# A change to a kernel

A Trainium2 kernel in raw Bass. Each change is traced through the code before it is run; then its result is given, and at the end why.

## The inputs

The reference program's inputs, by name, type and shape:

~~~text
x: float32 [4, 2048, 512]
ctx_2048: float32 [4, 77, 1024]
mask_BxS2_if0: int32 [4, 77]
L0_xattn_W_in: float32 [512, 512]
L0_xattn_b_in: float32 [512]
L0_xattn_g_res: float32 [512]
L0_xattn_g_init: float32 [1024]
L0_ffn_clip_x: float32 [1]
L0_ffn_clip_down: float32 [1]
L0_ffn_w_gate: float32 [1408, 512]
L0_ffn_w_up: float32 [1408, 512]
L0_ffn_w_down: float32 [512, 1408]
~~~

## The kernel

This version passes the check below. Parts that the changes do not touch are left out, as marked.

~~~python
import math
from contextlib import ExitStack
import numpy as np
import concourse.bass as bass
from concourse import mybir
F32 = mybir.dt.float32
F16 = mybir.dt.float16
BF16 = mybir.dt.bfloat16
I32 = mybir.dt.int32
ALU = mybir.AluOpType
ACT = mybir.ActivationFunctionType
AX = mybir.AxisListType
P = 128
BATCH, SEQ, D = 4, 2048, 512
DG = 1024
NP = 77
INNER = 1408
TILES = BATCH * SEQ // P
GT = 4
GROUPS = TILES // GT
GTOK = GT * P
KC = D // P
IC = INNER // P
PAIRS = GROUPS // 2
PT = 2 * GT
PARTS = ((0, 4), (4, 8), (8, IC))
LN_EPS, RMS_EPS, EPSILON = 1e-5, 1e-5, 1e-3
QMAX = 127.0
MAGIC = 1.5 * 2.0 ** 23
X_UP = 2.0 ** 11
W_TOP = 256.0
HOT = 2.0 ** 15
TAB_TOP = X_UP * W_TOP / HOT
def at_least(eng, sem, value):
    if not isinstance(value, int) or value > 0:
        eng.wait_ge(sem, value)
def build(nc, x_in, ctx_in, lens_in, w_in, b_in, g_res, g_init, clip_x, clip_down, w_gate, w_up, w_down, out):
    x_v = x_in.rearrange("b s d -> (b s) d").rearrange("(g p j) d -> g p (j d)", g=GROUPS, p=P)
    out_v = out.rearrange("b s d -> (b s) d").rearrange("(g p j) d -> g p (j d)", g=GROUPS, p=P)
    h_dram = nc.dram_tensor("h_spill", [GROUPS, P, IC * GTOK], F32).ap()
    es = ExitStack()
    with es:
        def sb(name, shape, dt):
            return es.enter_context(nc.sbuf_tensor(name, shape, dt))
        def sem(name):
            return es.enter_context(nc.semaphore(name))
# ... lines 47 to 52 left out
        work = sb("work", [P, 44032 // 4], F32)
# ... lines 54 to 57 left out
        def view(lo, n_bytes, dt):
            return work[:, lo // 4:(lo + n_bytes) // 4].bitcast(dt)
# ... lines 60 to 77 left out
        def scratch(lo, n_bytes, dt):
            return xs[:, lo // 4:(lo + n_bytes) // 4].bitcast(dt)
        w_raw = scratch(32768, 8192, F32).rearrange("p (c d) -> p c d", c=KC)
        squares = scratch(32768, 4096, F32)[0:NP, :]
        ctx_s = scratch(40960, 16384, F32)[0:NP, :].rearrange("q (b d) -> q b d", b=BATCH)
# ... lines 83 to 100 left out
        def small(name, n, dt=F32):
            return sb(name, [P, n], dt)
# ... lines 103 to 107 left out
        EARLY = TILES - PT
# ... lines 109 to 136 left out
        NAMES = ("wtop", "wtop_all", "inv_m", "w_up", "tab_up", "down", "clipx", "clipd", "sigx", "sigd",
                 "xsq", "xsq_all", "xmax", "xscale", "xinv", "hmax", "hmax_all", "hscale", "hinv", "tmp", "tmp2")
        def s(name, n=1):
            k = NAMES.index(name)
            return sc[:, k:k + n]
        bank = [es.enter_context(nc.psum_tensor(f"bank{i}", [P, 512], F32)) for i in range(8)]
        psT, psO, psSq = bank[0:2], bank[2:4], bank[4:6]
        psG, psU, psX = bank[0:2], bank[2:4], bank[4:6]
        psF = bank[0:2] + bank[6:8]
        (clips_loaded, cols_loaded, rows_loaded, lens_loaded, gcol_loaded, ctx_loaded, win_loaded, id_made, tri_made, lmat_made,
         pool_step, dve_step, act_step, w_turned, w_taken, lens_ready, ends_done, ctx_var, ctx_std, ctx_normed,
         dep_done, dep_taken, dep_ready, ge_ready, counted, cnt_taken, hot_done, clips_exp, to_reduce, reduced, w_scale_ready,
         whi_done, tabhi_done, tablo_done, sdrow_done, sdrow_taken, scratch_free) = [sem(n) for n in (
            "clips_loaded cols_loaded rows_loaded lens_loaded gcol_loaded ctx_loaded win_loaded id_made tri_made lmat_made "
            "pool_step dve_step act_step w_turned w_taken lens_ready ends_done ctx_var ctx_std ctx_normed "
            "dep_done dep_taken dep_ready ge_ready counted cnt_taken hot_done clips_exp to_reduce reduced w_scale_ready "
            "whi_done tabhi_done tablo_done sdrow_done sdrow_taken scratch_free").split()]
        (gu_loaded, gu_max_done, gu_inv_ready, gu_shifted, gu_nat_ready, gu_turned, dn_loaded, dn_max_done,
         dn_scale_done, dn_inv_ready, gu_scale_done, dn_shifted, dn_nat_ready, dn_turned) = [
            sem(n) for n in (
                "gu_loaded gu_max_done gu_inv_ready gu_shifted gu_nat_ready gu_turned dn_loaded dn_max_done "
                "dn_scale_done dn_inv_ready gu_scale_done dn_shifted dn_nat_ready dn_turned").split()]
        weights_taken = [sem("weights_taken6"), sem("weights_taken7")]
        x_loaded = [sem("x_loaded_even"), sem("x_loaded_odd")]
        (stats_done, aggr_done, var_ready, std_ready, rr_done, norm_ready, xn_done, turned, hi_done, lo_done,
         mm_done, x2_done, mean_done, sq_done, max_done) = [sem(n) for n in (
            "stats_done aggr_done var_ready std_ready rr_done norm_ready xn_done turned hi_done lo_done "
            "mm_done x2_done mean_done sq_done max_done").split()]
        (xvar_ready, xstd_done, first_ready, first_scaled, first_rounded, first_done, xinv_ready, sgu_ready,
         xmax_ready, xroot_done, xscale_ready, v_done, rnd_done, xq_done, xq_turned,
         xqT_done, gate_done, up_done, silu_done, h_done, hmax_done, hrun_done, hscale_ready) = [sem(n) for n in (
            "xvar_ready xstd_done first_ready first_scaled first_rounded first_done xinv_ready sgu_ready "
            "xmax_ready xroot_done xscale_ready v_done rnd_done xq_done xq_turned "
            "xqT_done gate_done up_done silu_done h_done hmax_done hrun_done hscale_ready").split()]
        h_stored = [sem(f"h_stored{p}") for p in range(3)]
        h_loaded = [[sem(f"h_loaded{b}{p}") for p in range(3)] for b in range(2)]
        (hs_first, hr_first, hq_first, hs_done, hr_done, hq_done, part_used, y_summed, y_scaled, y_added,
         y_added_dve) = [sem(n) for n in (
            "hs_first hr_first hq_first hs_done hr_done hq_done part_used y_summed y_scaled y_added "
            "y_added_dve").split()]
        stored = [sem("stored_even"), sem("stored_odd")]
        block = es.enter_context(nc.Block())
        class At:
            def __init__(self, i):
                self.i = i
                self.static = isinstance(i, int)
            def tile(self, off):
                return PT * self.i + off
            def group(self, off):
                return 2 * self.i + off
            def chunk(self, off):
                return 2 * IC * self.i + off
            def col(self, off):
                t = self.tile(off)
                return slice(t, t + 1) if self.static else bass.ds(t, 1)
            def batch(self, off):
                return self.tile(off) // (SEQ // P)
            def loads(self, n):
                return self.i + (n + 1) // 2
            def has(self, off, unit, total):
                return not self.static or 0 <= unit * self.i + off < total
        def gu_chunks(at):
            return 2 if not at.static else max(0, min(2, IC - 2 * at.i))
        def gu_before(at):
            return 2 if not at.static else (gu_chunks(At(at.i - 1)) if at.i else 0)
        def gu_count(at):
            return 4 * at.i if not at.static else min(4 * at.i, 2 * IC)
        def has_dn(at):
            return not at.static or at.i < KC
        def dn_before(at):
            return not at.static or 1 <= at.i <= KC
        def weight_pairs(eng, body):
            body(At(0))
            with eng.Fori(1, KC) as i:
                body(At(i))
            for i in range(KC, PAIRS):
                body(At(i))
        CHUNKS = SEQ // 512
        PIECES = [(b, c) for b in range(BATCH) for c in (*range(CHUNKS), "recurrence")]
        for b, place in ((1, 11), (BATCH - 1, 15)):
            PIECES.remove((b, "recurrence"))
            PIECES.insert(place, (b, "recurrence"))
        FIRST = CHUNKS + 1
        def pieces_of(m):
            return PIECES[FIRST + 2 * m:FIRST + 2 * m + 2]
        def by_dve(at, off, j):
            if not at.static or at.group(off) < GROUPS - 2:
                return False
            return at.group(off) == GROUPS - 1 or j >= 2
        def pieces_h(at, h, p):
            c0, c1 = PARTS[p]
            if at.static and at.group(h) == 0 and p == 0:
                return (0, 1), (1, 2), (2, c1)
            return ((c0, c1),)
        def pairs(eng, body):
            body(At(0))
            with eng.Fori(1, PAIRS - 1) as i:
                body(At(i))
            body(At(PAIRS - 1))
        @block.sync
        def _(sp):
# ... lines 238 to 241 left out
            def load_x(at, h):
                at_least(sp, x_loaded[h], 16 * at.i)
                sp.dma_start(xs[:, bass.ds(at.group(h) * (GT * D), GT * D)],
                             x_v[at.group(h), :, :]).then_inc(x_loaded[h], 16)
# ... lines 246 to 249 left out
            def load_pair(at):
                n = gu_chunks(at)
                if n:
                    at_least(sp, gu_nat_ready, gu_count(at))
                    for w in range(2):
                        rows = w_gu[w][bass.ds(2 * at.i, n), :, :].rearrange("c p d -> p c d")
                        sp.dma_start(raw_gu[:, w * n:(w + 1) * n, :], rows).then_inc(gu_loaded, 16)
                if at.static and at.i == 6:
                    sp.wait_ge(gu_nat_ready, 2 * IC)
                load_x(At(at.i + 1), 0)
                if has_dn(at):
                    at_least(sp, dn_nat_ready, at.i)
                    sp.dma_start(raw_dn, w_dn[at.i, :, :]).then_inc(dn_loaded, 16)
                if at.static and at.i == 5:
                    sp.wait_ge(dn_nat_ready, KC)
                if at.static and at.i == 6:
# ... lines 266 to 268 left out
            load_pair(At(0))
            sp.wait_ge(scratch_free, 1)
            with sp.Fori(1, KC) as i:
                load_pair(At(i))
            for i in range(KC, PAIRS - 1):
                load_pair(At(i))
            def store_h(at):
                for h in range(2):
                    if at.static and at.group(h) == GROUPS - 1:
                        continue
                    for p, (c0, c1) in enumerate(PARTS):
                        sp.wait_ge(h_done, at.chunk(IC * h + c1))
                        sp.dma_start(h_dram[at.group(h), :, c0 * GTOK:c1 * GTOK],
                                     h2[:, c0:c1, :].rearrange("p c n -> p (c n)")).then_inc(h_stored[p], 16)
            pairs(sp, store_h)
            def load_h(group, b):
                for p, (c0, c1) in enumerate(PARTS):
                    yield lambda p=p, c0=c0, c1=c1: sp.dma_start(
                        hin[b][:, c0:c1, :].rearrange("p c n -> p (c n)"),
                        h_dram[group, :, c0 * GTOK:c1 * GTOK]).then_inc(h_loaded[b][p], 16)
# ... lines 289 to 293 left out
            def step(at):
                for h in range(2):
                    if at.has(h + 2, 2, GROUPS):
                        for p, go in enumerate(load_h(at.group(h + 1), h)):
                            sp.wait_ge(hr_done, 3 * at.group(h) + p + 1)
                            go()
                    if at.has(h - 1, 2, GROUPS):
                        store_out(at, h - 1)
            def store_out(at, off):
                if by_dve(at, off, GT - 1):
                    sp.wait_ge(y_added, 4 * GROUPS - 6)
                    sp.wait_ge(y_added_dve, 2)
                else:
                    sp.wait_ge(y_added, 4 * at.group(off) + 4)
                group = GROUPS - 1 if at.static and at.group(off) == 0 else at.group(off - 1)
                sp.dma_start(out_v[group, :, :], xs[:, bass.ds(group * (GT * D), GT * D)]).then_inc(
                    stored[off % 2], 16)
# ... lines 311 to 320 left out
        def _(pool):
# ... lines 322 to 350 left out
            def reduce(n, one, every):
                pool.wait_ge(to_reduce, n)
                nc.gpsimd.partition_all_reduce(s(every), s(one), P, bass.bass_isa.ReduceOp.max).then_inc(reduced, 1)
            reduce(1, "wtop", "wtop_all")
            def integers(at):
                for u in range(2 * gu_chunks(at)):
                    pool.wait_ge(gu_shifted, gu_count(at) + u + 1)
                    if u == 0:
                        at_least(pool, gu_turned, 2 * at.i)
                    nc.gpsimd.tensor_tensor(nat_gu[:, u, :], raw_gu[:, u, :], magic[:, 0:1].to_broadcast([P, D]),
                                            ALU.subtract).then_inc(gu_nat_ready, 1)
                if has_dn(at):
                    pool.wait_ge(dn_shifted, at.i + 1)
                    at_least(pool, dn_turned, 2 * at.i)
                    nc.gpsimd.tensor_tensor(nat_dn, raw_dn, magic[:, 0:1].to_broadcast([P, INNER]), ALU.subtract
                                            ).then_inc(dn_nat_ready, 1)
# ... lines 367 to 369 left out
            def add_y(at):
                for m in range(PT):
                    if by_dve(at, m // GT, m % GT):
                        continue
                    t = TILES - GT + m if at.static and at.group(m // GT) == 0 else at.tile(m - GT)
                    pool.wait_ge(y_scaled, at.tile(m + 1))
                    nc.gpsimd.tensor_tensor(x2[:, t, :], x2[:, t, :], ys[:, m % GT, :], ALU.add).then_inc(y_added, 1)
            pairs(pool, add_y)
        @block.tensor
        def _(pe):
# ... lines 380 to 387 left out
            for k in range(KC):
# ... lines 389 to 391 left out
                last.then_inc(w_turned, 1)
            def piece(b, c):
                n = PIECES.index((b, c))
                ps = bank[6 + n % 2][0:NP, :]
                if n >= 2:
                    b2, c2 = PIECES[n - 2]
                    if c2 == "recurrence":
                        pe.wait_ge(dep_taken, b2 + 1)
                    else:
                        pe.wait_ge(cnt_taken, CHUNKS * b2 + c2 + 1)
                if c == "recurrence":
                    pe.wait_ge(ctx_normed, min(b, 1) + 1)
                    nc.tensor.matmul(ps, lmat_r[:, b, :], ctx_s[:, b, 0:D], start=True, stop=True).then_inc(dep_done, 1)
                else:
                    if c == 0:
                        pe.wait_ge(ge_ready, b + 1)
                    nc.tensor.matmul(ps, ones16, ge[:, b % 2, c * 512:(c + 1) * 512], start=True, stop=True
                                     ).then_inc(counted, 1)
            for c in range(CHUNKS):
                piece(0, c)
            def turn(at, off):
                pe.wait_ge(xn_done, at.tile(off + 1))
                at_least(pe, lo_done, at.tile(off - 1))
                for k in range(KC):
                    last = nc.tensor.transpose(psT[off % 2][:, k * P:(k + 1) * P],
                                               xn[:, off % 2, k * P:(k + 1) * P], id32[:, :])
                last.then_inc(turned, 1)
            def product(at, off):
                z = off % 2
                ps = psO[z][:, :]
                pe.wait_ge(hi_done, at.tile(off + 1))
                at_least(pe, x2_done, at.tile(off - 1))
                for k in range(KC):
                    nc.tensor.matmul(ps, hiT[:, z, k, :], whi[:, k, :], start=(k == 0), stop=False)
                    nc.tensor.matmul(ps, hiT[:, z, k, :], wlo[:, k, :], start=False, stop=False)
                if at.static and at.i == 0 and off == 0:
                    pe.wait_ge(tablo_done, 1)
                one_hot = hot[:, at.group(off // GT), :, off % GT]
                b = at.batch(off)
                nc.tensor.matmul(ps, one_hot, tabhi[:, b, :], start=False, stop=False)
                nc.tensor.matmul(ps, one_hot, tablo[:, b, :], start=False, stop=False)
                pe.wait_ge(lo_done, at.tile(off + 1))
                for k in range(KC):
                    last = nc.tensor.matmul(ps, loT[:, z, k, :], whi[:, k, :], start=False, stop=(k == KC - 1))
                last.then_inc(mm_done, 1)
            def turn_gu(at):
                n = gu_before(at)
                pe.wait_ge(cnt_taken, CHUNKS * BATCH)
                pe.wait_ge(gu_nat_ready, gu_count(at))
                for w in range(2):
                    ps = bank[6 + w][:, :].bitcast(BF16).rearrange("p (c k i) -> p c k i", c=2, k=KC)
                    for c in range(n):
                        for k in range(KC):
                            last = nc.tensor.transpose(ps[:, c, k, :], nat_gu[:, w * n + c, k * P:(k + 1) * P],
                                                       id16[:, :])
                    last.then_inc(gu_turned, 1)
            def turn_dn(at, z):
                if z == 0:
                    pe.wait_ge(dn_nat_ready, at.i)
                pe.wait_ge(weights_taken[z], 2 * at.i - 1)
                ps = bank[6 + z][:, :].bitcast(BF16).rearrange("p (c e) -> p c e", e=P)
                for c in range(8 * z, min(8 * z + 8, IC)):
                    last = nc.tensor.transpose(ps[:, c - 8 * z, :], nat_dn[:, c * P:(c + 1) * P], id16[:, :])
                last.then_inc(dn_turned, 1)
            def phase1(at):
                for m in range(PT):
                    if m == 1 and gu_before(at):
                        turn_gu(at)
                    if m == 3 and dn_before(at):
                        turn_dn(at, 0)
                        turn_dn(at, 1)
                    if at.has(m + 1, PT, TILES):
                        turn(at, m + 1)
                    if at.static and at.i == 0:
                        for b, c in pieces_of(m):
                            piece(b, c)
                    product(at, m)
            pe.wait_ge(w_taken, KC)
            turn(At(0), 0)
            piece(0, "recurrence")
            weight_pairs(pe, phase1)
            pe.wait_ge(lo_done, TILES)
            for z in range(2):
                pe.wait_ge(weights_taken[z], (IC + 1) // 2 + KC)
            for j in range(GT):
                pe.wait_ge(xn_done, TILES + j + 1)
                for k in range(KC):
                    last = nc.tensor.transpose(psF[k][:, j * P:(j + 1) * P], xn[:, j % 2, k * P:(k + 1) * P], id32[:, :])
                last.then_inc(turned, 1)
            def turn_xq(at, goff, jj):
                n = 2 * at.group(goff - 1) + jj
                pe.wait_ge(xq_done, n + 1)
                at_least(pe, xqT_done, n - 1)
                ps = psX[jj][:, :].bitcast(BF16).rearrange("p (j k n) -> p j k n", j=2, k=KC)
                for j in range(2):
                    for k in range(KC):
                        last = nc.tensor.transpose(ps[:, j, k, :], xq[:, 2 * jj + j, k * P:(k + 1) * P], id16[:, :])
                last.then_inc(xq_turned, 1)
            def phase2(at):
                for h in range(2):
                    first = at.static and at.group(h) == 0
                    if not first:
                        pe.wait_ge(xqT_done, 2 * at.group(h - 1) + 2)
# ... lines 495 to 511 left out
            for c in range(KC):
                k = 2 * IC + c
                last = nc.tensor.matmul(bank[4][:, c * P:(c + 1) * P], wscale[:, k:k + 1].to_broadcast([P, P]),
                                        id32[:, :], start=True, stop=True)
            last.then_inc(sdrow_done, 1)
            def phase3(at):
                for h in range(2):
                    if at.static and at.i == 0 and h == 1:
                        pe.wait_ge(sdrow_taken, 1)
                    at_least(pe, y_scaled, at.tile(GT * (h - 1)))
                    for p, (c0, c1) in enumerate(PARTS):
# ... lines 523 to 533 left out
                        if p < 2:
                            last.then_inc(part_used, 1)
            pairs(pe, phase3)
        @block.scalar
        def _(act):
            with nc.allow_non_contiguous_dma(reason="a few hundred numbers"):
                act.dma_start(gi_col[:, :], g_init[0:D].rearrange("(k p) -> p k", p=P)).then_inc(cols_loaded, 16)
                act.dma_start(b_col[:, :], b_in.rearrange("(k p) -> p k", p=P)).then_inc(cols_loaded, 16)
            act.dma_start(s("clipx"), clip_x.rearrange("(o d) -> o d", o=1).to_broadcast([P, 1])).then_inc(clips_loaded, 16)
            act.dma_start(ctx_s, ctx_in.rearrange("b q d -> q b d")).then_inc(ctx_loaded, 16)
            act.dma_start(s("clipd"), clip_down.rearrange("(o d) -> o d", o=1).to_broadcast([P, 1])).then_inc(
                clips_loaded, 16)
            act.dma_start(gi_row, g_init[0:D].rearrange("(o d) -> o d", o=1).to_broadcast([NP, D])).then_inc(
                rows_loaded, 16)
            act.dma_start(b_row, b_in.rearrange("(o d) -> o d", o=1).to_broadcast([NP, D])).then_inc(rows_loaded, 16)
            def square_ctx(b):
                if b:
                    act.wait_ge(act_step, b)
                nc.scalar.activation(squares, ctx_s[:, b, :], ACT.Square,
                                     accum_out=css[0:NP, b:b + 1]).then_inc(act_step, 1)
            def root_ctx(b0, b1):
                act.wait_ge(ctx_var, b0 + 1 if b0 == 0 else 2)
                nc.scalar.activation(css[0:NP, BATCH + b0:BATCH + b1], css[0:NP, BATCH + b0:BATCH + b1], ACT.Sqrt
                                     ).then_inc(ctx_std, 1)
            def count(b, c):
                act.wait_ge(counted, CHUNKS * b + c + 1)
                if b >= 2 and c == 0:
                    act.wait_ge(hot_done, b - 1)
                nc.scalar.activation(cnt[:, b % 2, c * 512:(c + 1) * 512], bank[6 + PIECES.index((b, c)) % 2][0:NP, :],
                                     ACT.Relu, bias=minus_one[0:NP, :]).then_inc(cnt_taken, 1)
            def high_tab(b):
                act.wait_ge(dep_ready, b + 1)
                nc.scalar.activation(tabhi[:, b, :], dep[:, b, :], ACT.Copy, scale=s("tab_up")[0:NP, :]
                                     ).then_inc(tabhi_done, 1)
            def normalise(at, off):
                if off % GT == 0:
                    act.wait_ge(norm_ready, at.group(off // GT) + 1)
                at_least(act, turned, at.tile(off - 1))
                z, g = off % 2, off // GT % 2
                c = GT * g + off % GT
                nc.scalar.activation(xn[:, z, :], x2[:, at.tile(off), :], ACT.Identity, scale=rr[:, c:c + 1],
                                     bias=nm[:, c:c + 1]).then_inc(xn_done, 1)
            def high(at, off):
                act.wait_ge(turned, at.tile(off + 1))
                at_least(act, mm_done, at.tile(off - 1))
                z = off % 2
                nc.scalar.copy(hiT[:, z].rearrange("p k n -> p (k n)"), psT[z][:, :]).then_inc(hi_done, 1)
            def squares2(at, off):
                act.wait_ge(mean_done, at.tile(off + 1))
                at_least(act, max_done, at.tile(off - 1))
                t = at.tile(off)
                nc.scalar.activation(psSq[off % 2][:, :], x2[:, t, :], ACT.Square, bias=nm2[:, at.col(off)],
                                     accum_out=ssq[:, at.col(off)]).then_inc(sq_done, 1)
            def root(at, goff):
                z = goff % 2
                act.wait_ge(var_ready, at.group(goff) + 1)
                nc.scalar.activation(vv[:, GT * z:GT * z + GT], vv[:, GT * z:GT * z + GT], ACT.Sqrt
                                     ).then_inc(std_ready, 1)
            def shift_gu(at, u):
                if u == 0:
                    act.wait_ge(gu_inv_ready, at.i + 1)
                nc.scalar.activation(raw_gu[:, u, :], raw_gu[:, u, :], ACT.Identity, scale=winv[:, u:u + 1],
                                     bias=magic[:, 0:1]).then_inc(gu_shifted, 1)
            def shift_dn(at):
                act.wait_ge(dn_inv_ready, at.i + 1)
                nc.scalar.activation(raw_dn, raw_dn, ACT.Identity, scale=winv[:, 4:5], bias=magic[:, 0:1]
                                     ).then_inc(dn_shifted, 1)
            def take_gu(at, w):
                n = gu_before(at)
                act.wait_ge(gu_turned, 2 * at.i - 1 + w)
                ps = bank[6 + w][:, :].bitcast(BF16).rearrange("p (c k i) -> p k c i", c=2, k=KC)
                to = wguT[:, w, :, bass.ds((at.i - 1) * (2 * P), n * P)].rearrange("p k (c i) -> p k c i", c=n)
                nc.scalar.copy(to, ps[:, :, 0:n, :]).then_inc(weights_taken[w], 1)
            def take_dn(at, z):
                act.wait_ge(dn_turned, 2 * at.i - 1 + z)
                ps = bank[6 + z][:, :].bitcast(BF16).rearrange("p (c e) -> p c e", e=P)
                c0, c1 = 8 * z, min(8 * z + 8, IC)
                nc.scalar.copy(wdT[:, c0:c1, bass.ds((at.i - 1) * P, P)], ps[:, 0:c1 - c0, :]).then_inc(weights_taken[z], 1)
            def phase1(at):
                for m in range(PT):
                    if at.has(m + 1, PT, TILES):
                        high(at, m + 1)
                    if m % GT == 1 and at.has(m // GT + 1, 2, GROUPS):
                        root(at, m // GT + 1)
                    if at.has(m + 2, PT, TILES):
                        normalise(at, m + 2)
                    if m in (1, 2) and gu_before(at):
                        take_gu(at, m - 1)
# ... lines 622 to 626 left out
                    if m == 7 and has_dn(at):
                        shift_dn(at)
                    if at.static and at.i == 0:
                        setup_part(m)
                    if at.static and at.i == PAIRS - 1:
                        if m == 3:
                            act.wait_ge(xvar_ready, 1)
# ... lines 634 to 638 left out
            def normalise_first(j):
                if j == 0:
                    act.wait_ge(first_ready, 1)
                act.wait_ge(turned, TILES + j - 1)
                nc.scalar.activation(xn[:, j % 2, :], x2[:, j, :], ACT.Identity, scale=r2[:, j:j + 1],
                                     bias=bq[:, j:j + 1]).then_inc(xn_done, 1)
            def setup_part(m):
                for b, c in pieces_of(m):
                    if c != "recurrence":
                        count(b, c)
                if m == 0:
                    for b in range(1, BATCH):
                        square_ctx(b)
                if m == 1:
                    root_ctx(1, BATCH)
                for b, when in ((1, 4), (2, 5), (3, 6)):
                    if m == when:
                        high_tab(b)
            for c in range(CHUNKS):
                count(0, c)
            act.wait_ge(clips_loaded, 32)
            nc.scalar.activation(s("sigx", 2), s("clipx", 2), ACT.Exp, scale=-1.0).then_inc(clips_exp, 1)
            root(At(0), 0)
            act.wait_ge(ctx_loaded, 16)
            act.wait_ge(w_turned, KC)
            square_ctx(0)
            normalise(At(0), 0)
            root_ctx(0, 1)
            act.wait_ge(w_scale_ready, 1)
            for k in range(KC):
                nc.scalar.activation(whi[:, k, :], wp[:, k, :], ACT.Copy, scale=s("w_up")).then_inc(whi_done, 1)
            normalise(At(0), 1)
            high(At(0), 0)
            high_tab(0)
            weight_pairs(act, phase1)
            squares2(At(PAIRS), -2)
            squares2(At(PAIRS), -1)
            act.wait_ge(xvar_ready, 2)
            nc.scalar.activation(r2[:, EARLY:], t64[:, EARLY:], ACT.Sqrt).then_inc(xstd_done, 1)
            normalise_first(2)
            normalise_first(3)
            act.wait_ge(xmax_ready, 1)
            nc.scalar.activation(s("xmax"), s("xsq_all"), ACT.Sqrt).then_inc(xroot_done, 1)
# ... lines 682 to 689 left out
            def scale_x(at, goff, j):
                if at.static and at.group(goff) == 1 and j == 0:
                    act.wait_ge(first_rounded, KC)
                    act.wait_ge(xscale_ready, 1)
                at_least(act, rnd_done, 2 * at.group(goff - 1) + j // 2)
                off = GT * goff + j
                nc.scalar.activation(v2[:, j % 2, :], x2[:, at.tile(off), :], ACT.Identity, scale=r2[:, at.col(off)],
                                     bias=bq[:, at.col(off)]).then_inc(v_done, 1)
            def take_xqT(at, goff, jj):
                act.wait_ge(xq_turned, 2 * at.group(goff - 1) + jj + 1)
                ps = psX[jj][:, :].bitcast(BF16).rearrange("p (j k n) -> p j k n", j=2, k=KC)
                to = xqT[:, goff % 2, :, 2 * jj * P:2 * (jj + 1) * P].rearrange("p k (j n) -> p j k n", j=2)
                nc.scalar.copy(to, ps).then_inc(xqT_done, 1)
# ... lines 703 to 717 left out
            def scale_h(at, h):
                for p, (c0, c1) in enumerate(PARTS):
                    if h % 2 or not (at.static and at.group(h) == 0):
                        act.wait_ge(h_loaded[h % 2][p], 16 * at.loads(h))
                    for lo, hi in pieces_h(at, h, p):
                        part = hin[h % 2][:, lo:hi, :].rearrange("p c n -> p (c n)")
                        nc.scalar.activation(part, part, ACT.Identity, scale=s("hinv"), bias=magic[:, 0:1]
                                             ).then_inc(hs_first if hi < c1 else hs_done, 1)
            def phase3(at):
                for h in range(2):
                    if at.has(h + 1, 2, GROUPS):
                        scale_h(at, h + 1)
# ... lines 730 to 732 left out
        def _(dve):
            steps = [0]
            def link(ins):
                steps[0] += 1
                ins.then_inc(dve_step, 1)
                dve.wait_ge(dve_step, steps[0])
# ... lines 739 to 757 left out
            def reached(b):
                if b >= 2:
                    dve.wait_ge(counted, CHUNKS * (b - 1))
                nc.vector.tensor_scalar(ge[:, b % 2, :], iota_t, pos[:, b:b + 1], first[0:NP, b:b + 1],
                                        ALU.is_ge, ALU.mult).then_inc(ge_ready, 1)
# ... lines 763 to 779 left out
            nc.vector.tensor_scalar(s("wtop"), s("wtop"), 1e-30, None, ALU.max).then_inc(to_reduce, 1)
            def var_ctx(b0, b1):
                dve.wait_ge(act_step, b1)
                nc.vector.tensor_scalar(css[0:NP, BATCH + b0:BATCH + b1], css[0:NP, b0:b1], 1.0 / DG, RMS_EPS,
                                        ALU.mult, ALU.add).then_inc(ctx_var, 1)
            def norm_ctx(b0, b1):
                dve.wait_ge(ctx_std, min(b0, 1) + 1)
                dve.wait_ge(lmat_made, 3)
                link(nc.vector.reciprocal(css[0:NP, 2 * BATCH + b0:2 * BATCH + b1], css[0:NP, BATCH + b0:BATCH + b1]))
                for b in range(b0, b1):
                    k = 2 * BATCH + b
                    last = nc.vector.tensor_scalar(lmat_r[:, b, :], lmat, css[0:NP, k:k + 1], None, ALU.mult)
                last.then_inc(ctx_normed, 1)
            def one_hot(b):
                dve.wait_ge(cnt_taken, CHUNKS * (b + 1))
                nc.vector.tensor_scalar(hot_b[:, b, :], cnt[:, b % 2, :], pcol[0:NP, :], HOT,
                                        ALU.is_equal, ALU.mult).then_inc(hot_done, 1)
            def table(b):
                dve.wait_ge(dep_done, b + 1)
                if b == 0:
                    dve.wait_ge(rows_loaded, 32)
                nc.vector.tensor_tensor(dep[:, b, :], bank[6 + PIECES.index((b, "recurrence")) % 2][0:NP, :], gi_row,
                                        ALU.mult).then_inc(dep_taken, 1)
                dve.wait_ge(dep_taken, b + 1)
                nc.vector.tensor_tensor(dep[:, b, :], dep[:, b, :], b_row, ALU.add).then_inc(dep_ready, 1)
            def low_tab(b):
                dve.wait_ge(tabhi_done, b + 1)
                nc.vector.scalar_tensor_tensor(tablo[:, b, :], dep[:, b, :], s("tab_up")[0:NP, :], tabhi[:, b, :],
                                               ALU.mult, ALU.subtract).then_inc(tablo_done, 1)
            def bn(at, off):
                if off % GT == 0:
                    dve.wait_ge(x_loaded[off // GT % 2], 16 * at.loads(off // GT + 1))
                nc.vector.bn_stats(stv[:, off // GT % 2, off % GT, :], x2[:, at.tile(off), :]).then_inc(stats_done, 1)
            def gather(at, goff):
                z = goff % 2
                for j in range(GT):
                    nc.vector.bn_aggr(mvv[:, z, j, :], stv[:, z, j, :]).then_inc(aggr_done, 1)
                dve.wait_ge(aggr_done, at.tile(GT * goff + GT))
                nc.vector.tensor_scalar(vv[:, GT * z:GT * z + GT], mvv[:, z, :, 1], (1.0 + RMS_EPS) / X_UP ** 2,
                                        LN_EPS * RMS_EPS / X_UP ** 2, ALU.mult, ALU.add).then_inc(var_ready, 1)
            def inverse(at, goff):
                z = goff % 2
                c = slice(GT * z, GT * z + GT)
                dve.wait_ge(std_ready, at.group(goff) + 1)
                nc.vector.reciprocal(rr[:, c], vv[:, c]).then_inc(rr_done, 1)
                dve.wait_ge(rr_done, at.group(goff) + 1)
                nc.vector.scalar_tensor_tensor(nm[:, c], mvv[:, z, :, 0], -1.0, rr[:, c], ALU.mult, ALU.mult
                                               ).then_inc(norm_ready, 1)
            def low_part(at, off):
                z = off % 2
                dve.wait_ge(hi_done, at.tile(off + 1))
                at_least(dve, mm_done, at.tile(off - 1))
                nc.vector.tensor_tensor(loT[:, z].rearrange("p k n -> p (k n)"), psT[z][:, :],
                                        hiT[:, z].rearrange("p k n -> p (k n)"), ALU.subtract).then_inc(lo_done, 1)
            def residual(at, off):
                dve.wait_ge(mm_done, at.tile(off + 1))
                t = at.tile(off)
                nc.vector.scalar_tensor_tensor(x2[:, t, :], psO[off % 2][:, :], s("down"), x2[:, t, :], ALU.mult,
                                               ALU.add, accum_out=sum2[:, off % PT:off % PT + 1]).then_inc(x2_done, 1)
            def mean(at, off):
                dve.wait_ge(x2_done, at.tile(off + 1))
                nc.vector.tensor_scalar(nm2[:, at.col(off)], sum2[:, off % PT:off % PT + 1], -1.0 / D, None, ALU.mult
                                        ).then_inc(mean_done, 1)
            def largest(at, off):
                dve.wait_ge(sq_done, at.tile(off + 1))
                nc.vector.tensor_reduce(msq[:, at.col(off)], psSq[off % 2][:, :], AX.X, ALU.max).then_inc(max_done, 1)
            def max_dn(at):
                dve.wait_ge(dn_loaded, 16 * at.i + 16)
                nc.vector.tensor_reduce(wmax[:, 4:5], raw_dn, AX.X, ALU.max, apply_absolute_value=True
                                        ).then_inc(dn_max_done, 1)
            def scale_dn(at):
                dve.wait_ge(dn_max_done, at.i + 1)
                k = 2 * IC + at.i
                col = slice(k, k + 1) if at.static else bass.ds(k, 1)
                nc.vector.tensor_scalar(wmax[:, 4:5], wmax[:, 4:5], 1.0 / QMAX, None, ALU.mult).then_inc(dn_scale_done, 1)
                dve.wait_ge(dn_scale_done, at.i + 1)
                at_least(dve, dn_shifted, at.i)
                nc.vector.reciprocal(winv[:, 4:5], wmax[:, 4:5]).then_inc(dn_inv_ready, 1)
                nc.vector.tensor_copy(wscale[:, col], wmax[:, 4:5])
            def max_gu(at, u):
                if u == 0:
                    dve.wait_ge(gu_loaded, 32 * at.i + 32)
                nc.vector.tensor_reduce(wmax[:, u:u + 1], raw_gu[:, u, :], AX.X, ALU.max, apply_absolute_value=True
                                        ).then_inc(gu_max_done, 1)
            def scale_gu(at):
                n = gu_chunks(at)
                dve.wait_ge(gu_max_done, gu_count(at) + 2 * n)
                nc.vector.tensor_scalar(wmax[:, 0:2 * n], wmax[:, 0:2 * n], 1.0 / QMAX, None, ALU.mult
                                        ).then_inc(gu_scale_done, 1)
                dve.wait_ge(gu_scale_done, at.i + 1)
                at_least(dve, gu_shifted, gu_count(at))
                nc.vector.reciprocal(winv[:, 0:2 * n], wmax[:, 0:2 * n]).then_inc(gu_inv_ready, 1)
                nc.vector.tensor_copy(wsc[:, :, bass.ds(2 * at.i, n)],
                                      wmax[:, 0:2 * n].rearrange("p (w c) -> p w c", w=2))
            def phase1(at):
                for m in range(PT):
# ... lines 876 to 887 left out
                    if m % GT == 0 and group_next:
                        dve.wait_ge(stats_done, at.tile(GT * goff + GT))
# ... lines 890 to 902 left out
                    if m == 6 and has_dn(at):
                        scale_dn(at)
                    if at.static and at.i == 0:
                        setup_part(m)
                    if at.static and at.i == PAIRS - 1 and m == 2:
                        dve.wait_ge(sq_done, EARLY)
                        nc.vector.tensor_scalar(t64[:, 0:EARLY], ssq[:, 0:EARLY], 1.0 / D, LN_EPS, ALU.mult, ALU.add
                                                ).then_inc(xvar_ready, 1)
                    if at.static and at.i == PAIRS - 1 and m == 4:
                        early_norms()
            def newton(root, square, tmp):
                link(nc.vector.reciprocal(tmp, root))
                link(nc.vector.tensor_tensor(tmp, tmp, square, ALU.mult))
                link(nc.vector.tensor_tensor(tmp, tmp, root, ALU.add))
                link(nc.vector.tensor_scalar(root, tmp, 0.5, None, ALU.mult))
            def early_norms():
                e = slice(0, EARLY)
                dve.wait_ge(max_done, EARLY)
                link(nc.vector.reciprocal(tmp64[:, e], t64[:, e]))
                link(nc.vector.tensor_tensor(tmp64[:, e], tmp64[:, e], msq[:, e], ALU.mult))
                link(nc.vector.tensor_reduce(xpart[:, 0:1], tmp64[:, e], AX.X, ALU.max))
                dve.wait_ge(xstd_done, 1)
                newton(r2[:, e], t64[:, e], tmp64[:, e])
                link(nc.vector.reciprocal(r2[:, e], r2[:, e]))
                nc.vector.tensor_tensor(bq[:, 0:GT], nm2[:, 0:GT], r2[:, 0:GT], ALU.mult).then_inc(first_ready, 1)
            def setup_part(m):
                if m == 0:
                    reached(2)
                if m == 1:
                    var_ctx(1, BATCH)
                if m == 2:
                    norm_ctx(1, BATCH)
                    one_hot(1)
                    reached(3)
                if m == 3:
                    table(1)
                if m == 4:
                    low_tab(1)
                    table(2)
                if m == 5:
                    one_hot(2)
                    low_tab(2)
                    table(3)
                if m == 6:
                    low_tab(3)
                if m == 7:
                    one_hot(3)
                    dve.wait_ge(clips_exp, 1)
                    link(nc.vector.tensor_scalar(s("sigx", 2), s("sigx", 2), 1.0, None, ALU.add))
                    link(nc.vector.reciprocal(s("sigx", 2), s("sigx", 2)))
                    nc.vector.tensor_scalar(s("sigx", 2), s("sigx", 2), 1.0 / QMAX, None, ALU.mult).then_inc(
                        scratch_free, 1)
            for j in range(GT):
                bn(At(0), j)
            dve.wait_ge(stats_done, GT)
            gather(At(0), 0)
            dve.wait_ge(reduced, 1)
            link(nc.vector.reciprocal(s("inv_m"), s("wtop_all")))
            nc.vector.tensor_scalar(s("w_up"), s("inv_m"), W_TOP, None, ALU.mult).then_inc(w_scale_ready, 1)
            nc.vector.tensor_scalar(s("down"), s("wtop_all"), 1.0 / (X_UP * W_TOP), None, ALU.mult)
            nc.vector.tensor_scalar(s("tab_up"), s("inv_m"), TAB_TOP, None, ALU.mult).then_inc(w_scale_ready, 1)
            inverse(At(0), 0)
            one_hot(0)
            var_ctx(0, 1)
            norm_ctx(0, 1)
            dve.wait_ge(w_scale_ready, 2)
            for k in range(KC):
                dve.wait_ge(whi_done, k + 1)
                nc.vector.scalar_tensor_tensor(wlo[:, k, :], wp[:, k, :], s("w_up"), whi[:, k, :], ALU.mult,
                                               ALU.subtract)
            table(0)
            low_part(At(0), 0)
            reached(1)
            low_tab(0)
            bn(At(0), GT)
            bn(At(0), GT + 1)
            weight_pairs(dve, phase1)
            end = At(PAIRS)
            residual(end, -1)
            mean(end, -1)
            largest(end, -3)
            largest(end, -2)
            late = slice(EARLY, TILES)
# ... lines 986 to 1006 left out
            for k in range(KC):
                dve.wait_ge(first_scaled, k + 1)
                nc.vector.tensor_scalar(xqT[:, 0, k, :], v2[:, k % 2, :], MAGIC, QMAX, ALU.subtract, ALU.min
                                        ).then_inc(first_rounded, 1)
                dve.wait_ge(first_rounded, k + 1)
                nc.vector.tensor_scalar(xqT[:, 0, k, :], xqT[:, 0, k, :], -QMAX - 1.0, None, ALU.max
                                        ).then_inc(first_done, 1)
            def round_x(at, goff, jj):
                n = 2 * at.group(goff - 1) + jj
                dve.wait_ge(v_done, 2 * n + 2)
                at_least(dve, xq_turned, n - 1)
                part = xq[:, 2 * jj:2 * jj + 2, :]
                nc.vector.tensor_scalar(part, v2, MAGIC, MAGIC, ALU.add, ALU.subtract).then_inc(rnd_done, 1)
                dve.wait_ge(rnd_done, n + 1)
                nc.vector.tensor_scalar(part, part, QMAX, -QMAX - 1.0, ALU.min, ALU.max).then_inc(xq_done, 1)
            def largest_h(at, n):
                dve.wait_ge(h_done, at.chunk(n + 1))
                nc.vector.tensor_reduce(hm[:, n:n + 1], h2[:, n % IC, :], AX.X, ALU.max, apply_absolute_value=True
                                        ).then_inc(hmax_done, 1)
# ... lines 1026 to 1049 left out
            def round_h(at, h):
                for p, (c0, c1) in enumerate(PARTS):
# ... lines 1052 to 1054 left out
                    else:
                        at_least(dve, y_summed, at.tile(GT * h))
# ... lines 1057 to 1071 left out
            def scale_y(at, off):
                for j in range(GT):
                    dve.wait_ge(y_summed, at.tile(GT * off + j + 1))
                    if by_dve(at, off - 1, j):
                        dve.wait_ge(y_added_dve, j - 1)
                    else:
                        at_least(dve, y_added, at.tile(GT * (off - 1) + j + 1))
                    nc.vector.scalar_tensor_tensor(ys[:, j, :], bank[4 * (off % 2) + j][:, :], s("hscale"),
                                                   sdrow, ALU.mult, ALU.mult).then_inc(y_scaled, 1)
                    if by_dve(at, off, j):
                        dve.wait_ge(y_scaled, at.tile(GT * off + j + 1))
                        t = TILES - 2 * GT + j + (0 if at.group(off) == GROUPS - 1 else -GT)
                        nc.vector.tensor_tensor(x2[:, t, :], x2[:, t, :], ys[:, j, :], ALU.add).then_inc(y_added_dve, 1)
            def phase3(at):
                for h in range(2):
                    if at.has(h - 1, 2, GROUPS):
                        scale_y(at, h - 1)
                    if at.has(h + 1, 2, GROUPS):
                        round_h(at, h + 1)
            round_h(At(0), 0)
            dve.wait_ge(sdrow_done, 1)
            nc.vector.tensor_copy(sdrow, bank[4][:, :]).then_inc(sdrow_taken, 1)
            pairs(dve, phase3)
            scale_y(At(PAIRS), -1)
INPUTS = ("x", "ctx_2048", "mask_BxS2_if0", "L0_xattn_W_in", "L0_xattn_b_in", "L0_xattn_g_res", "L0_xattn_g_init",
          "L0_ffn_clip_x", "L0_ffn_clip_down", "L0_ffn_w_gate", "L0_ffn_w_up", "L0_ffn_w_down")
def kernel(**inputs):
# ... lines 1099 to 1104 left out
    for name in INPUTS:
        a = np.ascontiguousarray(inputs[name])
        arrays[name] = a
        args.append(nc.dram_tensor(name, a.shape, mybir.dt.from_np(a.dtype), kind="ExternalInput").ap())
    out = nc.dram_tensor("out", (BATCH, SEQ, D), mybir.dt.float32, kind="ExternalOutput").ap()
# ... lines 1110 to 1113 left out
~~~

## The check

Each version is built for the chip and then run in the instruction-level simulator with its race detector on. The run must end, and the outputs must be finite and agree with the reference within bounds. A version can fail by a data race, a semaphore race, a deadlock, NaN or inf, wrong values, a read of memory that it has not written, or a refusal by the build. The simulator fills memory that was never written with NaN and refuses most reads of bytes that still belong to an earlier tile. The race detector takes semaphore waits and drains, with what follows from them, as order. Queue order serves between TensorE's matmuls and transposes, except in the row-tile case below; on another engine it does not order a compute instruction's write after an earlier compute instruction's read, whatever the distance. It also counts as data races, when nothing orders them, two engines on one PSUM bank and 32-partition quadrant, reads included; two matmuls from different row tiles of one tiling mode into one bank and quadrant; and two Pool instructions in which different Q7 cores both read or both write the same 16 partitions, the cores being counted from each operand's start partition. A wait on an engine's compute instruction covers its earlier compute instructions. Most reads of SBUF or PSUM bytes last written under another tensor's name are refused, padding included.

## Change 1, to the kernel above

~~~diff
--- before.py
+++ after.py
@@ -213,7 +213,7 @@
                 body(At(i))
         CHUNKS = SEQ // 512
         PIECES = [(b, c) for b in range(BATCH) for c in (*range(CHUNKS), "recurrence")]
-        for b, place in ((1, 11), (BATCH - 1, 15)):
+        for b, place in ((1, 11), (BATCH - 1, 17)):
             PIECES.remove((b, "recurrence"))
             PIECES.insert(place, (b, "recurrence"))
         FIRST = CHUNKS + 1
@@ -462,13 +462,13 @@
                         turn_dn(at, 1)
                     if at.has(m + 1, PT, TILES):
                         turn(at, m + 1)
+                    product(at, m)
                     if at.static and at.i == 0:
                         for b, c in pieces_of(m):
                             piece(b, c)
-                    product(at, m)
             pe.wait_ge(w_taken, KC)
+            piece(0, "recurrence")
             turn(At(0), 0)
-            piece(0, "recurrence")
             weight_pairs(pe, phase1)
             pe.wait_ge(lo_done, TILES)
             for z in range(2):
@@ -540,9 +540,9 @@
                 act.dma_start(gi_col[:, :], g_init[0:D].rearrange("(k p) -> p k", p=P)).then_inc(cols_loaded, 16)
                 act.dma_start(b_col[:, :], b_in.rearrange("(k p) -> p k", p=P)).then_inc(cols_loaded, 16)
             act.dma_start(s("clipx"), clip_x.rearrange("(o d) -> o d", o=1).to_broadcast([P, 1])).then_inc(clips_loaded, 16)
-            act.dma_start(ctx_s, ctx_in.rearrange("b q d -> q b d")).then_inc(ctx_loaded, 16)
             act.dma_start(s("clipd"), clip_down.rearrange("(o d) -> o d", o=1).to_broadcast([P, 1])).then_inc(
                 clips_loaded, 16)
+            act.dma_start(ctx_s, ctx_in.rearrange("b q d -> q b d")).then_inc(ctx_loaded, 16)
             act.dma_start(gi_row, g_init[0:D].rearrange("(o d) -> o d", o=1).to_broadcast([NP, D])).then_inc(
                 rows_loaded, 16)
             act.dma_start(b_row, b_in.rearrange("(o d) -> o d", o=1).to_broadcast([NP, D])).then_inc(rows_loaded, 16)
@@ -651,24 +651,26 @@
                         square_ctx(b)
                 if m == 1:
                     root_ctx(1, BATCH)
-                for b, when in ((1, 4), (2, 5), (3, 6)):
+                for b, when in ((1, 4), (2, 5), (3, 7)):
                     if m == when:
                         high_tab(b)
             for c in range(CHUNKS):
                 count(0, c)
             act.wait_ge(clips_loaded, 32)
             nc.scalar.activation(s("sigx", 2), s("clipx", 2), ACT.Exp, scale=-1.0).then_inc(clips_exp, 1)
-            root(At(0), 0)
             act.wait_ge(ctx_loaded, 16)
             act.wait_ge(w_turned, KC)
             square_ctx(0)
-            normalise(At(0), 0)
             root_ctx(0, 1)
+            root(At(0), 0)
             act.wait_ge(w_scale_ready, 1)
             for k in range(KC):
                 nc.scalar.activation(whi[:, k, :], wp[:, k, :], ACT.Copy, scale=s("w_up")).then_inc(whi_done, 1)
+                if k == 0:
+                    normalise(At(0), 0)
             normalise(At(0), 1)
             high(At(0), 0)
+            act.wait_ge(w_scale_ready, 2)
             high_tab(0)
             weight_pairs(act, phase1)
             squares2(At(PAIRS), -2)
@@ -942,10 +944,10 @@
                 if m == 5:
                     one_hot(2)
                     low_tab(2)
+                if m == 6:
                     table(3)
-                if m == 6:
+                if m == 7:
                     low_tab(3)
-                if m == 7:
                     one_hot(3)
                     dve.wait_ge(clips_exp, 1)
                     link(nc.vector.tensor_scalar(s("sigx", 2), s("sigx", 2), 1.0, None, ALU.add))
@@ -954,6 +956,9 @@
                         scratch_free, 1)
             for j in range(GT):
                 bn(At(0), j)
+                if j == 1:
+                    var_ctx(0, 1)
+            norm_ctx(0, 1)
             dve.wait_ge(stats_done, GT)
             gather(At(0), 0)
             dve.wait_ge(reduced, 1)
@@ -963,17 +968,15 @@
             nc.vector.tensor_scalar(s("tab_up"), s("inv_m"), TAB_TOP, None, ALU.mult).then_inc(w_scale_ready, 1)
             inverse(At(0), 0)
             one_hot(0)
-            var_ctx(0, 1)
-            norm_ctx(0, 1)
+            table(0)
             dve.wait_ge(w_scale_ready, 2)
             for k in range(KC):
                 dve.wait_ge(whi_done, k + 1)
                 nc.vector.scalar_tensor_tensor(wlo[:, k, :], wp[:, k, :], s("w_up"), whi[:, k, :], ALU.mult,
                                                ALU.subtract)
-            table(0)
             low_part(At(0), 0)
+            low_tab(0)
             reached(1)
-            low_tab(0)
             bn(At(0), GT)
             bn(At(0), GT + 1)
             weight_pairs(dve, phase1)
~~~

### Trace

1. The diff, in order.
 - PIECES: (3,"recurrence") goes to index 17 instead of 15; banks 6/7 through `6 + n % 2`.
 - PE `phase1`: `product(at, m)` moves ahead of the setup pieces; it touches banks 2/3, hiT, loT, whi, wlo, hot, tabhi, tablo.
 - PE prologue: `piece(0, "recurrence")` moves ahead of `turn(At(0), 0)`; banks 6 and 0.
 - ACT DMAs: the clipd and ctx_s loads swap.
 - ACT: `high_tab(3)` at m=7; `root(At(0), 0)` after root_ctx; `normalise(At(0), 0)` after whi k=0; new wait `w_scale_ready, 2`.
 - DVE setup: `table(3)` at m=6, `low_tab(3)` at m=7.
 - DVE prologue: var_ctx/norm_ctx go early, `table(0)` before the wlo loop, `low_tab(0)` before `reached(1)`.

2. PIECES by hand. Indices 9..19 become (2,0),(2,1),(1,r),(2,2),(2,3),(2,r),(3,0),(3,1),(3,r),(3,2),(3,3). m=5 gets (3,0),(3,1); m=6 gets (3,r),(3,2); m=7 gets (3,3). Is each bank freed? n=16 waits dep_taken 3 for (2,r); n=17 waits cnt_taken 13; n=18 waits 14; n=19 waits dep_taken 4. ACT counts in the same order, and `table(3)` finds bank 7 by `PIECES.index`. The numbers agree.

3. Can the setup moves deadlock? DVE m=6 `table(3)` waits dep_done 4, which PE gives at m=6 after product(6). That product needs lo_done 7, hi_done 7 and x2_done 5. ACT `high_tab(3)` at m=7 waits dep_ready 4, from DVE m=6. DVE `low_tab(3)` at m=7 waits tabhi_done 4, from ACT after count (3,3), whose piece needs dep_taken 4 from m=6. No cycle appears in printed lines; the placement of low_part and residual inside DVE `phase1` is left out. `scratch_free` is still signalled after low_tab(3) and one_hot(3).

4. Prologue cycle? DVE `var_ctx(0,1)` waits act_step 1; ACT reaches square_ctx(0) after clips_loaded, ctx_loaded, w_turned and count(0,c), with no wait on gather. `root_ctx` gets ctx_var 1, then `root` waits var_ready 1, which DVE gives after norm_ctx. `table(0)` waits dep_done 1: the recurrence piece needs ctx_normed 1 and cnt_taken 3, both given earlier. `normalise(At(0),0)` waits norm_ready 1 from `inverse`, which precedes `table(0)`. It advances.

5. Does high_tab(0) read tab_up in time? Its new line `act.wait_ge(w_scale_ready, 2)` orders it. DVE's own reads of w_up, tab_up and down follow `dve.wait_ge(w_scale_ready, 2)`. Closed. The DMA swap closes with `clips_loaded, 32` and `ctx_loaded, 16`.

6. Does moving `product` lose a wait? product(0) reads `wlo[:, k, :]` in its first loop, for k=0..3, before `pe.wait_ge(tablo_done, 1)` and before `pe.wait_ge(lo_done, ...)`. The writer is DVE's `scalar_tensor_tensor(wlo[:, k, :], ...)`, which carries no increment of its own. PE must therefore have waited on some later DVE instruction, directly or through another engine.
 Before the change, pieces_of(0) ran first: (1,0) waits `ge_ready, 2`, raised by `reached(1)`, which stood after the wlo loop; (1,1) waits `dep_taken, 1`, raised by `table(0)`, also after it. Both covered wlo.

7. The new PE waits up to that read, listed. `w_taken, KC`: before wlo. `piece(0,"recurrence")`: cnt_taken 3 (ACT) and ctx_normed 1 (DVE, now well before wlo). `turn(0)`: xn_done 1; lo_done 0 is skipped. `turn(1)`: xn_done 2; lo_done 0 is skipped. At At(0) gu_before is 0 and dn_before is false, so no weight turn. `product(0)`: hi_done 1; x2_done at -1 is skipped. Only ACT remains as a possible carrier.

8. Does hi_done 1 carry wlo through ACT? ACT before `high(At(0), 0)` waits, of DVE's counts, ctx_var 1, var_ready 1, w_scale_ready 1 and norm_ready 1, and all four precede the wlo loop on DVE. turned 1, like w_turned and counted, comes from PE itself. The added `w_scale_ready, 2` comes after high(0), and its increment precedes wlo anyway. whi_done runs from ACT to DVE, the wrong direction. No path leads from the wlo writes to PE's reads.

9. Could engine timing count as order? The Trainium skill's overview says engines run in parallel and synchronise only through semaphores. DVE may still be in wlo k=3 while ACT runs normalise(1) and high(0). The accesses are one SBUF tensor, a DVE write against a PE read, in static code fully printed.

10. Remaining places: product(0)'s tabhi, tablo and hot reads lie after `tablo_done, 1`, which follows one_hot(0) and low_tab(0); closed. Later products follow lo_done of tile 0, which covers wlo.

11. Weighing: no build refusal and no deadlock shows. The unordered wlo read in product(0) holds on every schedule as a missing ordering. A refused read of memory not yet written would need DVE to be actually late, which is only possible. The forecast is a data race on wlo.

Verdict before the run: it fails with a data race (chance of passing: 4 in 100).

### Result

The version failed with a data race.

~~~text
RaceCondition: Single-core race (core 0)
READ(work) without proper synchronization with prior op WRITE(work) which is DVE instruction #47, but this READ is only synchronized with DVE instructions through #43.
Prior Instruction I-4595 : DVE TensorScalarPtr wait:S[whi_done]>=1 out=[dt.float16@work_set+2048:[[22016, 128], [1, 512]]] in=[dt.float32@xs_set+14336:[[32768, 128], [1, 512]], dt.float32@sc_set+3:[[24, 128], [1, 1]], dt.float16@work_set:[[22016, 128], [1, 512]]] op0=AluOpType.mult reverse0=False op1=AluOpType.subtract reverse1=False apply_transpose=False is_tensor_scalar_addr=False is_scalar_tensor_tensor=True is_tensor_tensor_scan=False negate_second_output=False 
Current Instruction I-655 :  PE Matmult out=[dt.float32@bank2_set:[[512, 128], [1, 512]]] in=[dt.float16@work_set+2048:[[22016, 128], [1, 512]], dt.float16@work_set+18432:[[22016, 128], [1, 128]]] start_tensor_calc=False stop_tensor_calc=False tile_size=(128, 128) tile_position=(0, 0) 
~~~

## Trying a fix

Step 6 found this fault: the PE matmul I-655 into bank2 reads `wlo` (`work_set+2048`) in product(0), while PE is ordered only through DVE #43 and I-4595 is DVE #47. A repair needs a DVE increment after the wlo loop, waited on before that read; `lo_done` 1 is the first one.

~~~diff
--- before.py
+++ after.py
@@ -422,4 +422,6 @@
                 pe.wait_ge(hi_done, at.tile(off + 1))
                 at_least(pe, x2_done, at.tile(off - 1))
+                if at.static and at.i == 0 and off == 0:
+                    pe.wait_ge(lo_done, 1)
                 for k in range(KC):
                     nc.tensor.matmul(ps, hiT[:, z, k, :], whi[:, k, :], start=(k == 0), stop=False)
~~~

`low_part(At(0), 0)` follows all four wlo writes on DVE, so `lo_done` 1 covers them. It needs `hi_done` 1 and the DVE prologue, whose PE inputs, `turned` 1 and `dep_done` 1, precede product(0), so no cycle arises. The same wait value already stands later in product(0), and later increments come from DVE in order. The remaining risk is a second fault from the moved lines, resting on left-out code; it looks small. Chance of passing: 88 in 100.

The patched version passed the check.

The pass confirms that the race is gone, in the simulator only, not on a chip. The patch cures it with more order than needed: the first product's `whi` and `wlo` matmuls now also wait for `low_part(At(0), 0)`, which neither of them needs. The try's "needs a DVE increment after the wlo loop" is too strict: an increment on the last `wlo` write itself, waited on before the read, would also order it. The forecast's "PE inputs, `turned` 1 and `dep_done` 1" is incomplete: the DVE prologue also rests on `ends_done`, `w_turned` and, through `cnt_taken`, on `counted`; all three precede product(0).

## Why change 1 failed

The rule, that a read must be ordered after another engine's write by semaphore waits or drains, with what follows from them, comes from the check. The writer has no increment of its own, so a later instruction of its engine has to carry it; before the change the waits of `pieces_of(0)` did so by their place alone. The Trainium skill's overview calls unsynchronised access by parallel engines a real hazard, so a chip could multiply by stale values; that was not run.

The trace in hindsight. Steps 6 to 8 decided it and hold: the removed cover, the list of surviving waits, and the check that `hi_done` carries nothing past `norm_ready`. Step 7 has one slip: in `turn(At(0), 0)` the skipped wait is `at.tile(off - 1)`, which is -1 and not 0; it is skipped either way, so the conclusion stands. Its list also leaves out the waits of `piece(0, c)`, `ge_ready` 1 and `cnt_taken` 1 and 2, and those in the left-out lines at the head of the PE block; the message, which puts PE's order at DVE #43, shows that none of them covers `wlo`. Step 9's "fully printed" is false: the definition of `wlo` and those PE lines are left out, and it is the message that places both accesses in `work`. Step 7's placing of `w_taken` and step 10's link from `one_hot(0)`, which writes `hot_b`, to the `hot` operand rest on left-out lines. Step 3 left open where low_part and residual stand in DVE `phase1`; the patched version keeps the reordering and passed, so no deadlock showed there, and the bank reuse of step 2 also stands in the simulator.

To carry over. When a consumer is moved ahead of other work on its engine, list the waits of that work and check, for each buffer that the consumer touches, that a remaining wait still covers the other engines' accesses which must come first. A writer with no increment of its own is the easiest to miss, because no wait names it.
